# A change to a kernel

A Trainium2 kernel in Tile for eight cores. Each change is traced through the code before it is run; then its result is given, and at the end why.

## The inputs

From the reference program:

~~~python
kernel_name = 'mk_metaformer_d2_conv_nchw128_f904db'
~~~

The reference program's inputs, by name, type and shape, before any split over the cores:

~~~text
x: bfloat16 [32, 128, 32, 32]
L0_conv_gamma: bfloat16 [128]
L0_conv_beta: bfloat16 [128]
L0_conv_w_in: bfloat16 [256, 128]
L0_conv_b_in: bfloat16 [256]
L0_conv_w_ih: bfloat16 [512, 256]
L0_conv_b_ih: bfloat16 [512]
L0_conv_w_hh: bfloat16 [512, 512]
L0_conv_b_hh: bfloat16 [512]
L0_conv_w_out: bfloat16 [128, 512]
L0_conv_b_out: bfloat16 [128]
L0_ffn_router_w: bfloat16 [128, 8]
L0_ffn_router_b: bfloat16 [8]
L0_ffn_expert_w: bfloat16 [8, 128, 128]
L0_ffn_expert_b: bfloat16 [8, 128]
L1_conv_kernel: bfloat16 [128, 9, 1, 128]
L1_conv_bias: bfloat16 [128]
L1_ffn_W: bfloat16 [128, 128]
L1_ffn_V: bfloat16 [128, 128]
L1_ffn_gamma: bfloat16 [128]
L1_ffn_beta: bfloat16 [128]
~~~

## The kernel

This version passes the check below.

~~~python
from contextlib import ExitStack
import concourse.bass as bass
from concourse import mybir
from concourse.libnrt import PhysicalAddress, get_dma_mask_from_physical, logical_to_physical_core_id
from concourse.masks import make_identity
F32, F16, BF = mybir.dt.float32, mybir.dt.float16, mybir.dt.bfloat16
I32 = mybir.dt.int32
AF = mybir.ActivationFunctionType
ALU = mybir.AluOpType
AX = mybir.AxisListType
PSUM = bass.MemoryType.PSUM
GROUPS = [list(range(8))]
WARM = 28
WARM1 = 6
WARM_PE = 36
LATE = range(4, 8)
L, NC_ = 64, 64
TOL = 2.0 ** -7
SM = dict(gamma=0, beta=1, b_in=2, b_ih=4, b_hh=8, b_out=12, cb=13, g1=14, b1=15)
def input_shard_spec():
    return {"x": (("core_a", "core_b", "hbm"), None, None, None)}
def kernel(tc, ins, outs):
    nc = tc.nc
    mm, act, dve, pool = nc.tensor.matmul, nc.scalar.activation, nc.vector, nc.gpsimd
    out = outs[0]
    with tc.tile_pool(name="keep", bufs=1) as kp, tc.tile_pool(name="wk", bufs=2) as wk, \
            tc.tile_pool(name="pr", bufs=2, space=PSUM) as pr, tc.tile_pool(name="pw", bufs=4, space=PSUM) as pw:
        rnn_scope = ExitStack()
        rn = rnn_scope.enter_context(tc.tile_pool(name="rnn", bufs=1))
        dr = rnn_scope.enter_context(tc.tile_pool(name="dr", bufs=3, space=bass.MemoryType.DRAM))
        pre_scope = ExitStack()
        pre = pre_scope.enter_context(tc.tile_pool(name="pre", bufs=1))
        wide = [False, 0]
        def ps(long=False):
            if wide[0]:
                if long:
                    return pr.tile([128, 512], F32, name="accA")
                wide[1] += 1
                if wide[1] % 3 == 0:
                    return pr.tile([128, 512], F32, name="accB")
            return pw.tile([128, 512], F32, name="w")
        x_sb = kp.tile([128, 4096], BF, name="x_sb")
        for i in range(4):
            (nc.sync, nc.scalar)[i % 2].dma_start(out=x_sb[:, i * 1024:(i + 1) * 1024], in_=ins["x"][i].rearrange("c h w -> c (h w)"))
        idf = kp.tile([128, 128], F32, name="idf")
        make_identity(nc, idf[:])
        win_r = pre.tile([128, 2, 128], BF, name="win_r")
        nc.sync.dma_start(out=win_r[:], in_=ins["L0_conv_w_in"].rearrange("(m p) k -> p m k", p=128))
        wih_r = pre.tile([128, 4, 256], BF, name="wih_r")
        nc.scalar.dma_start(out=wih_r[:], in_=ins["L0_conv_w_ih"].rearrange("(m p) k -> p m k", p=128))
        wbig = pre.tile([128, 4, 512], BF, name="wbig")
        nc.sync.dma_start(out=wbig[:], in_=ins["L0_conv_w_hh"].rearrange("(m p) k -> p m k", p=128))
        smb = kp.tile([128, 16], BF, name="smb")
        for n_, (key, name, n) in enumerate((
                ("gamma", "L0_conv_gamma", 1), ("beta", "L0_conv_beta", 1), ("b_in", "L0_conv_b_in", 2),
                ("b_ih", "L0_conv_b_ih", 4), ("b_hh", "L0_conv_b_hh", 4), ("b_out", "L0_conv_b_out", 1),
                ("cb", "L1_conv_bias", 1), ("g1", "L1_ffn_gamma", 1), ("b1", "L1_ffn_beta", 1))):
            nc.sync.dma_start(out=smb[:, SM[key]:SM[key] + n], in_=ins[name].rearrange("(j p) -> p j", p=128))
        wout_r = kp.tile([128, 512], BF, name="wout_r")
        nc.sync.dma_start(out=wout_r[:], in_=ins["L0_conv_w_out"][:, :])
        rw = kp.tile([128, 8], BF, name="rw")
        nc.sync.dma_start(out=rw[:], in_=ins["L0_ffn_router_w"][:, :])
        rb1 = kp.tile([1, 8], BF, name="rb1")
        nc.sync.dma_start(out=rb1[:], in_=ins["L0_ffn_router_b"].rearrange("(o e) -> o e", o=1))
        ew = kp.tile([128, 8, 128], BF, name="ew")
        nc.sync.dma_start(out=ew[:], in_=ins["L0_ffn_expert_w"].rearrange("e d c -> d e c"))
        eb = kp.tile([128, 128], BF, name="eb")
        pool.memset(eb[:], 0.0)
        nc.sync.dma_start(out=eb[8:16, :], in_=ins["L0_ffn_expert_b"][:, :])
        ck = kp.tile([128, 9, 128], BF, name="ck")
        nc.sync.dma_start(out=ck[:], in_=ins["L1_conv_kernel"].rearrange("c k o d -> c (k o) d"))
        w1r = kp.tile([128, 128], BF, name="w1r")
        nc.sync.dma_start(out=w1r[:], in_=ins["L1_ffn_W"][:, :])
        v1r = kp.tile([128, 128], BF, name="v1r")
        nc.sync.dma_start(out=v1r[:], in_=ins["L1_ffn_V"][:, :])
        tch = kp.tile([128, 1], F32, name="tch")
        dve.memset(tch[:], 1.0)
        act(tch[:], tch[:], AF.Sqrt)
        one = kp.tile([128, 128], BF, name="one")
        dve.memset(one[:], 1.0)
        onef = kp.tile([128, 1], F32, name="onef")
        dve.memset(onef[:], 1.0)
        avg = kp.tile([128, 1], BF, name="avg")
        dve.memset(avg[:], 1.0 / 128)
        eps6 = kp.tile([128, 1], F32, name="eps6")
        dve.memset(eps6[:], 1e-6)
        nh = kp.tile([128, 32], F32, name="nh")
        dve.memset(nh[:], -0.5)
        idb = kp.tile([128, 128], BF, name="idb")
        idh = kp.tile([128, 128], F16, name="idh")
        cen = kp.tile([128, 128], BF, name="cen")
        dve.tensor_scalar(out=cen[:], in0=idf[:], scalar1=1.0 / 128, scalar2=None, op0=ALU.subtract)
        cenf = kp.tile([128, 128], F32, name="cenf")
        dve.tensor_scalar(out=cenf[:], in0=idf[:], scalar1=1.0 / 128, scalar2=None, op0=ALU.subtract)
        dve.tensor_copy(idb[:], idf[:])
        dve.tensor_copy(idh[:], idf[:])
        rbp = kp.tile([128, 4, 8], F32, name="rbp")
        for e in range(8):
            pool.memset(rbp[:, :, e:e + 1], -1e-6 * e)
        xg = rn.tile([128, 64, 4, 66], F16, name="xg")
        pool.memset(xg[:, :, :, 0:2], 0.0)
        gt = [kp.tile([128, 512], F16, name=f"gt{i}") for i in range(4)]
        for i in range(4):
            pool.memset(gt[i][:], 0.0)
        def center(xs, n, stat_rhs=None):
            pc = ps()
            mm(pc[:, 0:n], lhsT=cen[:], rhs=xs, start=True, stop=True)
            xc = wk.tile([128, 512], F16, name="xc", bufs=4)
            act(xc[:, 0:n], pc[:, 0:n], AF.Copy)
            yield 1
            sq = wk.tile([128, 512], BF, name="sq")
            act(sq[:, 0:n], pc[:, 0:n], AF.Square)
            yield 1
            pl = ps()
            plv = pl[:, 0:64].rearrange("p (j e) -> p j e", j=4)
            for j in range(n // 128):
                if stat_rhs is not None:
                    mm(plv[:, j, 0:8], lhsT=xc[:, j * 128:(j + 1) * 128], rhs=stat_rhs, start=True, stop=True)
                mm(plv[:, j, 8:9], lhsT=sq[:, j * 128:(j + 1) * 128], rhs=avg[:], start=True, stop=True)
            return xc, plv
        def rstd(plv, n, eps, dt):
            v = wk.tile([128, 4], F32, name="v4", bufs=4)
            j = n // 128
            act(v[:, 0:j], plv[:, 0:j, 8], AF.Copy, bias=eps)
            r = wk.tile([128, 4], dt, name="r4" + ("h" if dt == F16 else "f"), bufs=4)
            pool.tensor_tensor(out=r[:, 0:j], in0=v[:, 0:j], in1=nh[:, 0:j], op=ALU.pow)
            return r
        def spread(r, n=512, pr_=None):
            if pr_ is None:
                pr_ = ps()
            for j in range(n // 128):
                mm(pr_[:, j * 128:(j + 1) * 128], lhsT=r[:, j:j + 1].broadcast_to([128, 128]), rhs=idh[:], start=True, stop=True)
            return pr_
        ln0 = rn.tile([128, 64, 64], F16, name="ln0")
        sq0 = pre.tile([128, 8, 512], BF, name="sq0")
        r0 = kp.tile([128, 32], F16, name="r0")
        s0 = kp.tile([128, 32], F32, name="s0")
        bsum = kp.tile([128, 2, 8], F32, name="bsum")
        whh = kp.tile([128, 4, 512], BF, name="whh")
        wih = kp.tile([128, 2, 512], BF, name="wih")
        wou = kp.tile([128, 4, 128], BF, name="wou")
        win = kp.tile([128, 256], F32, name="win")
        wv1 = kp.tile([128, 2, 128], BF, name="wv1")
        w1T, v1T = wv1[:, 0, :], wv1[:, 1, :]
        pl0 = [pr.tile([128, 16], F32, name="accA"), pr.tile([128, 16], F32, name="accB")]
        dm = pr.tile([128, 128], F32, name="accB")
        def warm(k):
            for _ in range(k):
                mm(dm[:], lhsT=one[:], rhs=one[:], start=True, stop=True)
        def win_transpose():
            p = ps()
            for m in range(2):
                mm(p[:, m * 128:(m + 1) * 128], lhsT=win_r[:, m, :], rhs=idb[:], start=True, stop=True)
            dve.tensor_copy(win[:], p[:, 0:256])
        def transpose(w, k):
            p = ps()
            for m in range(4):
                mm(p[:, m * 128:(m + 1) * 128], lhsT=w[:, m, k * 128:(k + 1) * 128], rhs=idb[:], start=True, stop=True)
            return p
        def sqrts(h):
            sl = slice(16 * h, 16 * h + 16)
            act(s0[:, sl], pl0[h][:], AF.Sqrt, bias=eps6[:])
            with nc.allow_low_precision("fp16 is enough for a scale"):
                dve.reciprocal(out=r0[:, sl], in_=s0[:, sl])
        def variance(j):
            pc = ps()
            mm(pc[:], lhsT=cen[:], rhs=x_sb[:, j * 512:(j + 1) * 512], start=True, stop=True)
            act(sq0[:, j], pc[:], AF.Square)
        def varsum(j):
            for i in range(4):
                c = 4 * (j % 4) + i
                mm(pl0[j // 4][:, c:c + 1], lhsT=sq0[:, j, i * 128:(i + 1) * 128], rhs=avg[:], start=True, stop=True)
        def scale(j):
            pr_ = spread(r0[:, 4 * j:4 * j + 4])
            dve.scalar_tensor_tensor(out=ln0[:, :, 8 * j:8 * (j + 1)].rearrange("c p k -> c k p"),
                                     in0=pr_[:].rearrange("c (k p) -> c k p", p=64), scalar=1.0,
                                     in1=x_sb[:, j * 512:(j + 1) * 512].rearrange("c (k p) -> c k p", p=64),
                                     op0=ALU.mult, op1=ALU.mult, accum_out=bsum[:, 0, j:j + 1])
        def square(j):
            pc = ps()
            mm(pc[:], lhsT=cen[:], rhs=ln0[:, :, 8 * j:8 * j + 8], start=True, stop=True)
            jq = wk.tile([128, 512], BF, name="jk")
            act(jq[:], pc[:], AF.Square, accum_out=bsum[:, 1, j:j + 1])
        ENG = {mybir.EngineType.PE, mybir.EngineType.Activation, mybir.EngineType.DVE}
        order = ExitStack()
        order.enter_context(tc.manual_schedule(engines=ENG))
        warm(24)
        variance(0)
        variance(1)
        for j in range(2, 8):
            varsum(j - 2)
            variance(j)
            if j == 5:
                win_transpose()
                sqrts(0)
            warm(4)
        scale(0)
        scale(1)
        varsum(6)
        varsum(7)
        sqrts(1)
        for j in range(2, 8):
            scale(j)
            square(j - 2)
        square(6)
        square(7)
        psm = ps()
        mm(psm[:, 0:8], lhsT=cenf[:], rhs=bsum[:, 0, :], start=True, stop=True)
        part0 = kp.tile([128, 2], F32, name="part0")
        dve.tensor_reduce(out=part0[:, 0:1], in_=psm[:, 0:8], axis=AX.X, op=ALU.add)
        dve.tensor_reduce(out=part0[:, 1:2], in_=bsum[:, 1, :], axis=AX.X, op=ALU.add)
        sm = kp.tile([128, 16], F32, name="sm")
        dve.tensor_copy(sm[:], smb[:])
        bg = kp.tile([128, 4], F32, name="bg")
        dve.tensor_tensor(out=bg[:], in0=sm[:, 4:8], in1=sm[:, 8:12], op=ALU.add)
        for k in range(2):
            act(wih[:, k, :], transpose(wih_r, k)[:], AF.Copy)
        for k in range(2):
            act(whh[:, k, :], transpose(wbig, k)[:], AF.Copy)
        pw2 = transpose(wbig, 2)
        warm(24)
        act(tch[:], tch[:], AF.Tanh)
        def allreduce(part, tag, k=2):
            every = kp.tile([128, 8, k], F32, name="every" + tag)
            tot = kp.tile([128, k], F32, name="tot" + tag)
            with tc.collective(replica_groups=GROUPS, shared_outs=[every[:]], sems=1) as cc:
                (recv,) = cc.sems
                inc = cc.remote_dma_broadcast_einops(every[:], part[:], remote_sem=recv, repeat="R p f -> S p R f")
                cc.wait_inc(recv, inc, acquire=[every[:]])
            dve.tensor_reduce(out=tot[:], in_=every[:].rearrange("p r f -> p f r"), axis=AX.X, op=ALU.add)
            return tot
        def bn_affine(s1, s2, g, b, tag, now=None):
            mv = kp.tile([128, 6], F32, name="mv" + tag)
            n = 1.0 / 32768
            dve.scalar_tensor_tensor(out=mv[:, 2:3], in0=s1, scalar=n * n, in1=s1, op0=ALU.mult, op1=ALU.mult)
            dve.scalar_tensor_tensor(out=mv[:, 2:3], in0=s2, scalar=n, in1=mv[:, 2:3], op0=ALU.mult, op1=ALU.subtract)
            dve.tensor_scalar(out=mv[:, 2:3], in0=mv[:, 2:3], scalar1=0.0, scalar2=1e-5, op0=ALU.max, op1=ALU.add)
            pool.tensor_tensor(out=mv[:, 1:2], in0=mv[:, 2:3], in1=nh[:, 0:1], op=ALU.pow)
            if now:
                now(mv[:, 1:2])
            dve.tensor_scalar(out=mv[:, 4:5], in0=s1, scalar1=-n, scalar2=None, op0=ALU.mult)
            dve.tensor_tensor(out=mv[:, 3:4], in0=mv[:, 1:2], in1=g, op=ALU.mult)
            dve.scalar_tensor_tensor(out=mv[:, 5:6], in0=mv[:, 4:5], scalar=mv[:, 3:4], in1=b, op0=ALU.mult, op1=ALU.add)
            return mv[:, 3:4], mv[:, 5:6]
        wg = kp.tile([128, 256], F32, name="wg")
        dve.tensor_scalar(out=wg[:], in0=win[:], scalar1=sm[:, 0:1], scalar2=None, op0=ALU.mult)
        tot0 = allreduce(part0, "0")
        wa = kp.tile([128, 256], F16, name="wa")
        wz = kp.tile([128, 256], F16, name="wz")
        def weights0(r):
            dve.tensor_copy(whh[:, 2, :], pw2[:])
            dve.tensor_scalar(out=wa[:], in0=wg[:], scalar1=r, scalar2=None, op0=ALU.mult)
            pz0 = ps()
            mm(pz0[:, 0:256], lhsT=cen[:], rhs=wa[:], start=True, stop=True)
            act(wz[:, 0:128], pz0[:, 0:128], AF.Copy)
            act(wz[:, 128:256], pz0[:, 128:256], AF.Copy)
        a0, c0 = bn_affine(tot0[:, 0:1], tot0[:, 1:2], sm[:, 0:1], sm[:, 1:2], "0", weights0)
        pb = ps()
        for m in range(2):
            mm(pb[:, m:m + 1], lhsT=win[:, m * 128:(m + 1) * 128], rhs=c0, start=True, stop=True)
        bz = kp.tile([128, 2], F32, name="bz")
        dve.tensor_tensor(out=bz[:], in0=pb[:, 0:2], in1=sm[:, 2:4], op=ALU.add)
        dve.tensor_copy(whh[:, 3, :], transpose(wbig, 3)[:])
        def misc():
            p = ps()
            for k in range(4):
                mm(p[:, k * 128:(k + 1) * 128], lhsT=wout_r[:, k * 128:(k + 1) * 128], rhs=idb[:], start=True, stop=True)
            dve.tensor_copy(wou[:].rearrange("p a b -> p (a b)"), p[:])
            yield 1
            p = ps()
            mm(p[:, 256:384], lhsT=w1r[:], rhs=idb[:], start=True, stop=True)
            mm(p[:, 384:512], lhsT=v1r[:], rhs=idb[:], start=True, stop=True)
            dve.tensor_copy(wv1[:].rearrange("p a b -> p (a b)"), p[:, 256:512])
            yield 1
            prb = ps()
            mm(prb[:, 0:8], lhsT=one[0:1, :], rhs=rb1[:], start=True, stop=True)
            dve.tensor_tensor(out=rbp[:], in0=rbp[:], in1=prb[:, None, 0:8].broadcast_to([128, 4, 8]), op=ALU.add)
            yield 1
            pvv = ps()
            mm(pvv[:, 0:128], lhsT=v1r[:], rhs=v1r[:], start=True, stop=True)
            vab = wk.tile([128, 128], F32, name="vab")
            vrs = kp.tile([128, 1], F32, name="vrs")
            act(vab[:], pvv[:, 0:128], AF.Abs, accum_out=vrs[:])
            dve.tensor_scalar(out=bad[:, 0:1], in0=vrs[:], scalar1=1.21, scalar2=None, op0=ALU.is_gt)
        flg = kp.tile([1, 1], I32, name="flg")
        bad = kp.tile([128, 2], F32, name="bad")
        order.close()
        pre_scope.close()
        rn2 = rnn_scope.enter_context(tc.tile_pool(name="rnn2", bufs=1, reuse_waits="tile"))
        HA = rn2.tile([128, L, 2, NC_], F16, name="HA")
        HB = rn2.tile([128, L, 2, NC_], F16, name="HB")
        t2 = kp.tile([128, L, NC_], F16, name="t2")
        ln = kp.tile([128, L, NC_], F16, name="ln")
        order = ExitStack()
        order.enter_context(tc.manual_schedule(engines=ENG))
        hwA = [kp.tile([128, 2, NC_], F16, name=f"hwA{i}") for i in range(2)]
        hwB = [kp.tile([128, 2, NC_], F16, name=f"hwB{i}") for i in range(2)]
        def gates(p0, np_):
            n = 64 * np_
            inp = wk.tile([128, 2, 512], F16, name="inp")
            for m in range(2):
                pz = ps()
                mm(pz[:, 0:n], lhsT=wz[:, m * 128:(m + 1) * 128], rhs=ln0[:, p0:p0 + np_, :], start=True, stop=True)
                th = wk.tile([128, 512], F32, name="th")
                act(th[:, 0:n], pz[:, 0:n], AF.Tanh, bias=bz[:, m:m + 1])
                dve.scalar_tensor_tensor(out=inp[:, m, 0:n], in0=pz[:, 0:n], scalar=bz[:, m:m + 1], in1=th[:, 0:n],
                                         op0=ALU.add, op1=ALU.subtract)
                yield m + 1
            for m in range(4):
                pg = ps()
                for k in range(2):
                    mm(pg[:, 0:n], lhsT=wih[:, k, m * 128:(m + 1) * 128], rhs=inp[:, k, 0:n], start=k == 0, stop=k == 1)
                dst = xg[:, p0:p0 + np_, m, 2:66]
                src = pg[:, 0:n].rearrange("c (p k) -> c p k", p=np_)
                if m % 2 == 0:
                    act(dst, src, AF.Identity, bias=bg[:, m:m + 1])
                else:
                    dve.tensor_scalar(out=dst, in0=src, scalar1=bg[:, m:m + 1], scalar2=None, op0=ALU.add)
                if m % 2:
                    yield 1
        def step(p, shift, hin, hout):
            o = 1 if shift else 2
            g = xg[:, p, :, o:o + NC_]
            if hin is None:
                act(hout[0], g[:, 0:2, :], AF.Tanh)
                act(hout[1], g[:, 2:4, :], AF.Tanh)
                return
            acc = [pr.tile([128, 2, NC_], F32, name="accA"), pr.tile([128, 2, NC_], F32, name="accB")]
            for s in range(2):
                mm(acc[s][:], lhsT=idh[:], rhs=g[:, 2 * s:2 * s + 2, :], start=True, stop=False, skip_group_check=True)
            def w(k, m, last=False):
                mm(acc[m // 2][:, m % 2, :], lhsT=whh[:, k, m * 128:(m + 1) * 128], rhs=hin[k // 2][:, k % 2, :],
                   start=False, stop=last, skip_group_check=True)
            for k in range(2):
                for m in range(4):
                    w(k, m)
            for s in range(2):
                for k in (2, 3):
                    for m in (2 * s, 2 * s + 1):
                        w(k, m, k == 3)
                act(hout[s], acc[s][:], AF.Tanh)
        def post(p0, np_, by_dma, ig):
            P = slice(p0, p0 + np_)
            n, nj = 64 * np_, np_ // 2
            po = ps()
            for k in range(4):
                h = (HA if k < 2 else HB)[:, P, k % 2, :]
                mm(po[:, 0:n], lhsT=wou[:, k, :], rhs=h, start=k == 0, stop=k == 3)
                if k == 1:
                    yield 1
            t = wk.tile([128, 512], F16, name="t", bufs=4)
            dve.scalar_tensor_tensor(out=t[:, 0:n].rearrange("c (p k) -> c p k", p=np_), in0=po[:, 0:n].rearrange("c (p k) -> c p k", p=np_),
                                     scalar=sm[:, 12:13], in1=x_sb[:].rearrange("c (k p) -> c p k", p=L)[:, P, :],
                                     op0=ALU.add, op1=ALU.add)
            yield 2
            xc, plv = yield from center(t[:, 0:n], n, rw[:])
            rs = rstd(plv, n, 1e-5, F32)
            yield 2
            J = slice(0, nj)
            lg = wk.tile([128, 4, 8], F32, name="lg")
            dve.tensor_tensor(out=lg[:, J], in0=plv[:, J, 0:8], in1=rs[:, J, None].broadcast_to([128, nj, 8]), op=ALU.mult)
            dve.tensor_tensor(out=lg[:, J], in0=lg[:, J], in1=rbp[:, J], op=ALU.add)
            m8 = wk.tile([128, 4, 8], F32, name="m8")
            for j in range(nj):
                dve.max(m8[:, j, :], lg[:, j, :])
            s2 = wk.tile([128, 4, 1], F32, name="s2")
            dve.tensor_tensor(out=s2[:, J], in0=m8[:, J, 0:1], in1=m8[:, J, 1:2], op=ALU.add)
            u = wk.tile([128, 4, 8], F32, name="u")
            dve.scalar_tensor_tensor(out=u[:, J], in0=lg[:, J], scalar=2.0, in1=s2[:, J].broadcast_to([128, nj, 8]), op0=ALU.mult, op1=ALU.subtract)
            mk = wk.tile([128, 4, 8], F32, name="mk")
            dve.tensor_tensor(out=mk[:, J], in0=lg[:, J], in1=m8[:, J, 1:2].broadcast_to([128, nj, 8]), op=ALU.is_ge)
            mr = wk.tile([128, 4, 8], F32, name="mr")
            dve.tensor_tensor(out=mr[:, J], in0=mk[:, J], in1=rs[:, J, None].broadcast_to([128, nj, 8]), op=ALU.mult)
            yield 2
            act(u[:, J], u[:, J], AF.Sigmoid)
            gg = wk.tile([128, 4, 16], F16, name="gg", bufs=3)
            dve.tensor_tensor(out=gg[:, J, 0:8], in0=mr[:, J], in1=u[:, J], op=ALU.mult)
            dve.tensor_tensor(out=gg[:, J, 8:16], in0=mk[:, J], in1=u[:, J], op=ALU.mult)
            yield 2
            g16 = gt[ig]
            pt = ps()
            for j in range(nj):
                mm(pt[0:16, j * 128:(j + 1) * 128], lhsT=gg[:, j, :], rhs=idh[:], start=True, stop=True)
            act(g16[0:16, 0:n], pt[0:16, 0:n], AF.Copy)
            ga = wk.tile([128, 8, 512], F16, name="ga")
            for k, e in enumerate(by_dma):
                (nc.sync, nc.gpsimd)[k % 4 == 3].dma_start(out=ga[:, e, 0:n], in_=g16[e:e + 1, None, 0:n].broadcast_to([1, 128, n]))
            if len(by_dma) == 8:
                yield 4
            pes = [wk.tile([128, 512], F16, name=f"pe{e}") for e in range(8)]
            def experts(py, es, first=False):
                if first:
                    mm(py[:, 0:n], lhsT=eb[:], rhs=g16[:, 0:n], start=True, stop=False)
                for e in es:
                    mm(py[:, 0:n], lhsT=ew[:, e, :], rhs=pes[e][:, 0:n], start=False, stop=e == 7)
            py = None
            for e in range(0, 8, 2):
                pgs = []
                for e_ in (e, e + 1):
                    if e_ in by_dma:
                        g_ = ga[:, e_, 0:n]
                    else:
                        pg = ps()
                        for j in range(nj):
                            mm(pg[:, j * 128:(j + 1) * 128], lhsT=gg[:, j, e_:e_ + 1].broadcast_to([128, 128]), rhs=idh[:],
                               start=True, stop=True)
                        g_ = pg[:, 0:n]
                        if e_ % 2:
                            act(ga[:, e_, 0:n], g_, AF.Copy)
                            g_ = ga[:, e_, 0:n]
                    pgs.append(g_)
                for e_, g_ in zip((e, e + 1), pgs):
                    dve.tensor_tensor(out=pes[e_][:, 0:n], in0=g_, in1=xc[:, 0:n], op=ALU.mult)
                yield 1
                if e == 2:
                    py = ps(True)
                if e >= 2:
                    experts(py, (e - 2, e - 1), e == 2)
            experts(py, (6, 7))
            t2b = t2[:, P, :].rearrange("c p k -> c (p k)")
            dve.tensor_tensor(out=t2b, in0=py[:, 0:n], in1=t[:, 0:n], op=ALU.add)
            yield 2
            xc2, plv2 = yield from center(t2b, n)
            r2 = rstd(plv2, n, 1e-6, F16)
            yield 2
            pr2 = spread(r2, n)
            dve.tensor_tensor(out=ln[:, P, :].rearrange("c p k -> c (p k)"), in0=pr2[:, 0:n], in1=xc2[:, 0:n], op=ALU.mult)
        BLOCKS = {8: (0, 0), 16: (8, 1), 24: (16, 2), 32: (24, 3), 40: (32, 0), 48: (40, 1), 56: (48, 2), 60: (56, 3), 64: (60, 0)}
        slots = {}
        def run(gen, slot, at_most=None):
            slots.setdefault(slot, []).append(gen)
        def flush(slot):
            for gen in slots.pop(slot, ()):
                wait = next(gen, -1)
                if wait != -1:
                    run(gen, slot + (wait or 1))
        def zero_first(h):
            dve.memset(h.rearrange("p a (i k) -> p a i k", k=16)[:, :, :, 0:1], 0.0)
        g = gates(36, 2)
        next(g), next(g)
        warm(16)
        for _ in g:
            pass
        def first():
            for p0, np_, wait in ((38, 2, 0), (40, 4, 1), (44, 4, 2)):
                g = gates(p0, np_)
                next(g), next(g)
                yield wait
                next(g)
                if wait:
                    yield 1
                next(g)
                if p0 != 40:
                    yield 1
        f = first()
        next(f)
        run(f, 0)
        for p0, np_, at in ((48, 8, 6), (56, 8, 10), (0, 8, 14), (8, 8, 18), (16, 8, 23), (24, 8, 28), (32, 4, 34)):
            run(gates(p0, np_), at)
        run(misc(), 15)
        hin = None
        for i in range(WARM):
            hout = (hwA[i % 2][:], hwB[i % 2][:])
            step(L - WARM + i, True, hin, hout)
            hin = hout
            flush(i)
        h0 = (kp.tile([128, 2, NC_], F16, name="h0A"), kp.tile([128, 2, NC_], F16, name="h0B"))
        for s in range(2):
            dve.tensor_copy(h0[s][:], hin[s])
            zero_first(h0[s][:])
        guess = hin
        hin = (h0[0][:], h0[1][:])
        for p_ in range(L):
            hout = (HA[:, p_, :, :], HB[:, p_, :, :])
            step(p_, False, hin, hout)
            hin = hout
            if p_ + 1 in BLOCKS:
                b = BLOCKS[p_ + 1]
                run(post(b[0], p_ + 1 - b[0], range(8) if b[0] < 56 else LATE, b[1]), WARM + p_)
            if p_ < L - 1:
                flush(WARM + p_)
        order.close()
        wide[0] = True
        for i in range(WARM + L - 1, max(slots) + 60):
            flush(i)
        assert not slots
        wide[0] = False
        cbr = kp.tile([128, 128], BF, name="cbr")
        pool.memset(cbr[:], 0.0)
        nc.sync.dma_start(out=cbr[0:1, :], in_=ins["L1_conv_bias"].rearrange("(o c) -> o c", o=1))
        cin = [[kp.tile([128, 2, 40], BF, name=f"cin{g}{i}") for i in range(2)] for g in range(2)]
        for g in range(2):
            for i in range(2):
                pool.memset(cin[g][i][:], 0.0)
        x2 = kp.tile([128, 4, 1024], F16, name="x2")
        wxp = kp.tile([128, 4, 8 + 1024], F16, name="wxp")
        pool.memset(wxp[:, :, 0:8], 0.0)
        TAILS = {3: (0, 4), 7: (4, 4), 11: (8, 4), 15: (12, 4), 19: (16, 4), 23: (20, 4), **{r: (r - 1, 2) for r in (25, 27, 29, 31)}}
        w1s = kp.tile([128, len(TAILS)], F32, name="w1s")
        w2s = kp.tile([128, len(TAILS)], F32, name="w2s")
        def row(a, g, r):
            i = slice(2 * g, 2 * g + 2) if g is not None else slice(0, 4)
            return a[:, 32 * (r % 2):32 * (r % 2) + 32, :].rearrange("c p (i k) -> c i k p", k=16)[:, i, r // 2, :]
        ended = [0]
        xls = []
        def tail(r, nr, ib):
            n, last = 128 * nr, r >= 28
            pc = ps()
            mm(pc[:, 0:n], lhsT=cen[:], rhs=x2[:, :, r * 32:(r + nr) * 32], start=True, stop=True)
            xc = wk.tile([128, 512], F16, name="xc", bufs=4)
            sq = wk.tile([128, 512], BF, name="sq")
            if last:
                act(sq[:, 0:n], pc[:, 0:n], AF.Square)
                dve.tensor_copy(xc[:, 0:n], pc[:, 0:n])
            else:
                act(xc[:, 0:n], pc[:, 0:n], AF.Copy)
                yield 1
                act(sq[:, 0:n], pc[:, 0:n], AF.Square)
            yield 2
            pl = ps()[:, 0:64] if nr == 4 else pc[:, 256:320]
            plv = pl.rearrange("p (j e) -> p j e", j=4)
            for j in range(nr):
                mm(plv[:, j, 8:9], lhsT=sq[:, j * 128:(j + 1) * 128], rhs=avg[:], start=True, stop=True)
            rs = rstd(plv, n, 1e-5, F16)
            yield 3
            pr_ = spread(rs, n, None if nr == 4 else pc)
            yield 1
            xl = wk.tile([128, 512], F16, name="xl", bufs=5)
            xls.append(xl)
            for h in range(0, n, 256):
                dve.tensor_tensor(out=xl[:, h:h + 256], in0=pr_[:, h:h + 256], in1=xc[:, h:h + 256], op=ALU.mult)
                yield 1
            yield 1
            ended[0] += ended[0] > 0
            pq = pr.tile([128, 512], F32, name=("accA", "accB")[ended[0] % 2]) if ended[0] else ps()
            mm(pq[:, 0:n], lhsT=w1T, rhs=xl[:, 0:n], start=True, stop=True)
            wx, pqv = wxp[:, :, 8 + r * 32:8 + (r + nr) * 32], pq[:, 0:n].rearrange("c (i t) -> c i t", i=4)
            if r >= 16:
                dve.tensor_scalar(out=wx, in0=pqv, scalar1=1.0, scalar2=0.0, op0=ALU.mult, op1=ALU.add, accum_out=w1s[:, ib:ib + 1])
            else:
                act(wx, pqv, AF.Copy, accum_out=w1s[:, ib:ib + 1])
            yield 1
            jk = wk.tile([128, 512], BF, name="jk")
            act(jk[:, 0:n], pq[:, 0:n], AF.Square, accum_out=w2s[:, ib:ib + 1])
        def conv():
            with tc.manual_schedule(engines=ENG):
                for g in range(2):
                    dve.tensor_copy(cin[g][0][:, :, 4:36], row(ln, g, 0))
                for r in range(32):
                    pcv = [pr.tile([128, 2, 32], F32, name="accA" if g == 0 else "accB") for g in range(2)]
                    y = wk.tile([128, 4, 32], F16, name="y", bufs=6)
                    for g in range(2):
                        mm(pcv[g][:], lhsT=cbr[:], rhs=one[:, 0:64], start=True, stop=False)
                        for k in range(9):
                            mm(pcv[g][:], lhsT=ck[:, k, :], rhs=cin[g][r % 2][:, :, k:k + 32], start=False, stop=k == 8)
                        if r < 31:
                            dve.scalar_tensor_tensor(out=cin[g][(r + 1) % 2][:, :, 4:36], in0=pcv[g][:], scalar=0.0,
                                                     in1=row(ln, g, r + 1), op0=ALU.max, op1=ALU.add)
                        act(y[:, 2 * g:2 * g + 2, :], pcv[g][:], AF.Relu)
                    pool.tensor_tensor(out=x2[:, :, r * 32:(r + 1) * 32], in0=row(t2, None, r), in1=y[:], op=ALU.add)
                    if r in TAILS:
                        run(tail(*TAILS[r], list(TAILS).index(r)), r + (r < 30) + (r < 28))
                    if r < 31:
                        flush(r)
            ended[0] = 1
            for r in range(31, max(slots) + 20):
                flush(r)
            assert not slots
        slots = {}
        conv()
        df = kp.tile([128, 2, 2, NC_ - 1], F16, name="df")
        vm = kp.tile([128, 1], F32, name="vm")
        for s in range(2):
            dve.tensor_tensor(out=df[:, s], in0=guess[s][:, :, 1:NC_], in1=hin[s][:, :, 0:NC_ - 1], op=ALU.subtract)
        dve.tensor_reduce(out=vm[:], in_=df[:].rearrange("p a b c -> p (a b c)"), axis=AX.X, op=ALU.max, apply_absolute_value=True)
        dve.tensor_scalar(out=bad[:, 1:2], in0=vm[:], scalar1=TOL, scalar2=None, op0=ALU.is_le)
        dve.tensor_scalar(out=bad[:, 1:2], in0=bad[:, 1:2], scalar1=0.5, scalar2=None, op0=ALU.is_lt)
        ys = [kp.tile([128, 128], F16, name=f"ys{i}") for i in range(4)]
        for i in range(4):
            pool.memset(ys[i][:], 0.0)
        yw = [[kp.tile([128, 128], F16, name=f"yw{i}{j}") for j in range(2)] for i in range(4)]
        def vin(i, p, shift):
            o = (0 if shift else 8) + p
            pa = pr.tile([128, 128], F32, name="accA" if i == 0 else "accB") if i < 2 else ps()[:, 0:128]
            mm(pa[:], lhsT=idh[:], rhs=wxp[:, i, o:o + 1017:8], start=True, stop=False)
            return pa
        def vstep(pa, yin, yout):
            mm(pa[:], lhsT=v1T, rhs=yin, start=False, stop=True)
            act(yout, pa[:], AF.Sigmoid)
        def chain(i, ym, outb):
            cur = ys[i][:]
            steps = [(p, True) for p in range(8 - WARM1, 8)] + [(p, False) for p in range(8)]
            pa = vin(i, *steps[0])
            yield
            for n_, (p, shift) in enumerate(steps):
                y = yw[i][p % 2][:] if shift else ym[i][:, p, :]
                vstep(pa, cur, y)
                cur = y
                if p == 7 and shift:
                    dve.memset(cur[:, 0:1], 0.0)
                yield
                if n_ + 1 < len(steps):
                    pa = vin(i, *steps[n_ + 1])
                if not shift:
                    dve.tensor_tensor(out=outb[i][:, p::8], in0=x2[:, i, p::8], in1=cur, op=ALU.add)
                yield
        def norm1(tag):
            part1 = kp.tile([128, 3], F32, name="part1" + tag)
            dve.tensor_reduce(out=part1[:, 0:1], in_=w1s[:], axis=AX.X, op=ALU.add)
            dve.tensor_reduce(out=part1[:, 1:2], in_=w2s[:], axis=AX.X, op=ALU.add)
            dve.tensor_tensor(out=part1[:, 2:3], in0=bad[:, 0:1], in1=bad[:, 1:2], op=ALU.add)
            tot1 = allreduce(part1, "1" + tag, 3)
            a1, c1 = bn_affine(tot1[:, 0:1], tot1[:, 1:2], sm[:, 14:15], sm[:, 15:16], "1" + tag)
            for i in range(4):
                dve.tensor_scalar(out=wxp[:, i, 8:], in0=wxp[:, i, 8:], scalar1=a1, scalar2=c1, op0=ALU.mult, op1=ALU.add)
            return tot1
        dst = out.rearrange("(r i) c h w -> i c r (h w)", i=4)
        rnn_scope.close()
        with tc.tile_pool(name="l1", bufs=1) as l1:
            tot1 = norm1("")
            ym = [l1.tile([128, 8, 128], F16, name=f"ym{i}") for i in range(4)]
            outb = [l1.tile([128, 1024], BF, name=f"outb{i}") for i in range(4)]
            with tc.manual_schedule(engines={mybir.EngineType.PE, mybir.EngineType.Activation}):
                chains = [chain(i, ym, outb) for i in range(4)]
                pd = ps()
                for _ in range(WARM_PE):
                    mm(pd[:, 0:128], lhsT=w1T, rhs=xls[-1][:, 0:128], start=True, stop=True)
                next(chains[0]), next(chains[1])
                n_ = 0
                while chains:
                    at = chains[:2] + (chains[2 + n_ % 2:3 + n_ % 2] if n_ else [])
                    if n_ in (1, 2):
                        next(at[-1])
                    n_ += 1
                    for half in range(2):
                        for c_ in at:
                            if next(c_, -1) == -1 and c_ in chains:
                                chains.remove(c_)
                pf = ps()
                mm(pf[0:1, 0:1], lhsT=tot1[:, 2:3], rhs=onef[:], start=True, stop=True)
            dve.tensor_scalar(out=flg[:], in0=pf[0:1, 0:1], scalar1=0.5, scalar2=None, op0=ALU.is_gt)
            order = ExitStack()
            order.enter_context(tc.manual_schedule(engines={mybir.EngineType.SP, mybir.EngineType.Pool}))
            ev = [l1.tile([128, 7, 1024], BF, name=f"ev{i}") for i in range(4)]
            hear = l1.tile([128, 8, 2], F32, name="hear")
            pieces = [(i, p, p + n_) for i, n_ in ((0, 32), (1, 64), (2, 64), (3, 64)) for p in range(0, 128, n_)]
            pieces[2:4] = [(0, 64, 128)]
            nsem = len(pieces)
            with tc.collective(replica_groups=GROUPS, shared_outs=[e_[:] for e_ in ev] + [hear[:]], sems=nsem + 1) as cc:
                inc = cc.remote_dma_broadcast_einops(hear[:], bad[:], remote_sem=cc.sems[nsem], repeat="R p f -> S p R f")
                for arm in tc.SwitchCoreId([mybir.EngineType.Pool, mybir.EngineType.SP], n=128):
                    me, chip = arm.logical % 8, arm.logical - arm.logical % 8
                    cores = [PhysicalAddress.from_phys(logical_to_physical_core_id(chip + r, 0)) for r in range(8)]
                    masks = [get_dma_mask_from_physical(c_.phys, cores[0].phys) if r else 0 for r, c_ in enumerate(cores)]
                    if me:
                        for k, (i, p, q_) in enumerate(pieces):
                            cc.remote_dma(ev[i][p:q_, me - 1, :], outb[i][p:q_, :], remote_sem=cc.sems[k], pid=cores[0].pnc,
                                          routing_id=cores[0].rid, dma_engine_mask=masks[me])
                    else:
                        cc.wait_entry_barrier(synchronizes=[])
                        for k, (i, p, q_) in enumerate(pieces):
                            for o in {0: (0, 1), 5: (2, 3)}.get(k, ()):
                                (nc.sync, nc.gpsimd)[o % 2].dma_start(out=dst[o][:, 0, :], in_=outb[o][:])
                            cc.wait_inc(cc.sems[k], sum(m_.bit_count() for m_ in masks), acquire=[ev[i][p:q_]])
                            nc.sync.dma_start(out=dst[i][p:q_, 1:8, :], in_=ev[i][p:q_])
                cc.wait_inc(cc.sems[nsem], inc, acquire=[hear[:]])
        redo = nc.values_load(flg[:], min_val=0, max_val=1)
        order.close()
        with tc.If(redo > 0, preferred_fallthrough_block=False):
            with tc.tile_pool(name="fb", bufs=1) as fb:
                xg = fb.tile([128, 64, 4, 66], F16, name="xg2")
                pool.memset(xg[:, :, :, 0:2], 0.0)
                ln0 = fb.tile([128, 64, 64], F16, name="ln02")
                HA = fb.tile([128, L, 2, NC_], F16, name="HA2")
                HB = fb.tile([128, L, 2, NC_], F16, name="HB2")
                for j in range(8):
                    scale(j)
                for q_ in range(8):
                    for _ in gates(8 * q_, 8):
                        pass
                for s_ in range(2):
                    dve.memset((HA, HB)[s_][:, L - 1, :, :], 0.0)
                with tc.For_i(0, 16, 1):
                    for s_ in range(2):
                        dve.tensor_copy(h0[s_][:, :, 1:NC_], (HA, HB)[s_][:, L - 1, :, 0:NC_ - 1])
                        zero_first(h0[s_][:])
                    cur = (h0[0][:], h0[1][:])
                    for p_ in range(L):
                        ho = (HA[:, p_, :, :], HB[:, p_, :, :])
                        step(p_, False, cur, ho)
                        cur = ho
                for b in range(8):
                    for _ in post(8 * b, 8, (), b % 4):
                        pass
                conv()
            norm1("f")
            with tc.tile_pool(name="l1f", bufs=1) as l1:
                ym = [l1.tile([128, 8, 128], F16, name="ymf")] * 4
                outb = [l1.tile([128, 1024], BF, name=f"outbf{i}") for i in range(4)]
                ev = [l1.tile([128, 8, 1024], BF, name=f"evf{i}") for i in range(4)]
                for i in range(4):
                    with tc.For_i(0, 127, 1):
                        cur = ys[i][:]
                        for p_ in range(8):
                            vstep(vin(i, p_, False), cur, ym[i][:, p_, :])
                            cur = ym[i][:, p_, :]
                        dve.tensor_copy(ys[i][:, 1:128], ym[i][:, 7, 0:127])
                    dve.tensor_copy(yw[i][0][:, 1:128], ym[i][:, 7 - WARM1, 0:127])
                    dve.memset(yw[i][0][:, 0:1], 0.0)
                    dve.tensor_copy(ys[i][:], yw[i][0][:])
                    for _ in chain(i, ym, outb):
                        pass
                with tc.collective(replica_groups=GROUPS, shared_outs=[e_[:] for e_ in ev], sems=4) as cc:
                    incs = [cc.remote_dma_broadcast_einops(ev[i][:], outb[i][:], remote_sem=cc.sems[i], repeat="R p f -> S p R f")
                            for i in range(4)]
                    for i in range(4):
                        cc.wait_inc(cc.sems[i], incs[i], acquire=[ev[i][:]])
                for i in range(4):
                    nc.sync.dma_start(out=dst[i], in_=ev[i][:])
~~~

## The check

Each version is built for the chip and then run in the instruction-level simulator with its race detector on. The run must end, and the outputs must be finite and agree with the reference within bounds. A version can fail by a data race, a semaphore race, a deadlock, NaN or inf, wrong values, a read of memory that it has not written, or a refusal by the build. The simulator fills memory that was never written with NaN and refuses most reads of bytes that still belong to an earlier tile. Tile gives a tile its slot at its first write; tiles of one tag take their slots in the order in which the code first writes them, while other ready work may be reordered; a deadlock over slots is found when the kernel is built.

## Change 1, to the kernel above

~~~diff
--- before.py
+++ after.py
@@ -503,9 +503,12 @@
             return a[:, 32 * (r % 2):32 * (r % 2) + 32, :].rearrange("c p (i k) -> c i k p", k=16)[:, i, r // 2, :]
         ended = [0]
         xls = []
+        def free():
+            ended[0] += ended[0] > 0
+            return pr.tile([128, 512], F32, name=("accA", "accB")[ended[0] % 2]) if ended[0] else ps()
         def tail(r, nr, ib):
             n, last = 128 * nr, r >= 28
-            pc = ps()
+            pc = free()
             mm(pc[:, 0:n], lhsT=cen[:], rhs=x2[:, :, r * 32:(r + nr) * 32], start=True, stop=True)
             xc = wk.tile([128, 512], F16, name="xc", bufs=4)
             sq = wk.tile([128, 512], BF, name="sq")
@@ -531,8 +534,7 @@
                 dve.tensor_tensor(out=xl[:, h:h + 256], in0=pr_[:, h:h + 256], in1=xc[:, h:h + 256], op=ALU.mult)
                 yield 1
             yield 1
-            ended[0] += ended[0] > 0
-            pq = pr.tile([128, 512], F32, name=("accA", "accB")[ended[0] % 2]) if ended[0] else ps()
+            pq = free()
             mm(pq[:, 0:n], lhsT=w1T, rhs=xl[:, 0:n], start=True, stop=True)
             wx, pqv = wxp[:, :, 8 + r * 32:8 + (r + nr) * 32], pq[:, 0:n].rearrange("c (i t) -> c i t", i=4)
             if r >= 16:
@@ -543,6 +545,7 @@
             jk = wk.tile([128, 512], BF, name="jk")
             act(jk[:, 0:n], pq[:, 0:n], AF.Square, accum_out=w2s[:, ib:ib + 1])
         def conv():
+            ended[0] = 0
             with tc.manual_schedule(engines=ENG):
                 for g in range(2):
                     dve.tensor_copy(cin[g][0][:, :, 4:36], row(ln, g, 0))
~~~

### Trace

1. The diff, by hunk.
 - Hunk 1 adds `free()`: it bumps `ended[0]` if nonzero, then returns a `pr` tile tagged accA/accB, else `ps()`. `pc = ps()` in `tail` becomes `pc = free()`.
 - Hunk 2 replaces the two inline lines for `pq` by `free()`, the same text.
 - Hunk 3 puts `ended[0] = 0` at the head of `conv()`, which is called twice: on the main path and inside the `tc.If`.
 - Tags touched: accA and accB (2 banks each) and w (4 banks), 8 banks in all, unchanged. No semaphore, DMA or SBUF shape changes.

2. Which `pc` moves? Inside the row loop `ended[0]` is 0, so `free()` falls to `ps()`. Tails start at slot `r + (r < 30) + (r < 28)`: keys 3..23 at r+2, 25 at 27, 27 at 29, 29 at 30, 31 at 31. The loop flushes only `r < 31`, so only `tail(30, 2)` starts after `ended[0] = 1`. One `pc` per `conv()` changes tag.

3. The post-loop flush, run by hand from the yields.
 - `tail(16,4)` started at 21: 22, 24, 27, 28, 29, 30, then `pq` at 31.
 - `tail(20,4)` started at 25: 26, 28, spread at 31, `pq` at 35.
 - `tail(24,2)` started at 27: 28, 30, spread at 33, xl at 34, `pq` at 36.
 - `tail(26,2)`: `pq` at 38. `tail(28,2)`: 30, 32, 35, 36, 37, `pq` at 38.
 - `tail(30,2)`: `pc` at 31, statistics at 33, spread at 36, xl at 37, `pq` at 39.
 At slot 31 the list order is tail 20 (queued at 28), tail 16 (queued at 30), tail 30. So `ended` runs: pq16 = 2 accA, pc30 = 3 accB, pq20 = 4 accA, pq24 = 5 accB, then 38 gives 6 accA and 7 accB, and pq30 = 8 accA.

4. Can accB lock up? Its order is pcv row 30, pcv row 31, pc30, pq24, pq28. pc30 lives from 31 to the xl multiply at 37. pc30's first matmul reads `x2` row 31, which needs `y` from the Relu on pcv row 31; pc30 itself needs only one earlier accB bank, and row 30's is released by its own Relu and `cin` update. pq24 takes the other bank after row 31's readers. pq28 needs pq24 or pc30 back; pq24's readers are the `wx` write and the Square, neither of which needs pq28 or pc30. No cycle.

5. accA: pcv rows 30 and 31, pq16, pq20, pq26, pq30. Each `pq` is freed by its own two readers, and pq30 waits on tail 30's xl, which waits on nothing later in accA. The w tag loses one tile: pc24, pc26, pc28 and spread20 remain, which lightens it. The tail flush lies outside `tc.manual_schedule`, so it adds no fixed order either.

6. Is pc30 legal at its new home? The tile is `[128, 512]` F32, 2 KiB, one bank. `pc[:, 256:320]` and `spread(rs, n, pc)` over columns 0 to 255 fit. Every matmul there has `start=True, stop=True`, so nothing accumulates that another start could break; the Trainium skill's PSUM page says such a start clears written-bits over the bank, not data. The spread overwrites columns already read by Square and the `xc` copy; those belong to the same tile, so Tile orders them. A bank conflict with `pcv` would need a shared bank, and two live tiles never share one.

7. What does `ended[0] = 0` do in the fallback? Previously the counter stayed nonzero there, so loop `pq` tiles came from accA/accB. Now the second `conv()` takes them from w. Does w suffice under the manual order? `wide[0]` is False in both calls, `slots` is empty in both, so the traced sequence of tags equals the first call's, whose row loop is untouched by the change. Earlier w tiles are `post`'s, whose readers precede. Without the reset, a long-lived `pc` would sit between `pcv` rows; the reset prevents that.

8. Names: `ended` is bound before `free`, `conv` assigns an item rather than rebinding, and no other `free` exists. Later, `vin` for chains 0 and 1 takes accA and accB after pq28 and pq30; the chains already depend on `wxp` from those tails.

9. Weighing: the riskiest new access is pc30 holding an accB bank across slots 31 to 37 while pq24 and pq28 queue for the tag. It closes because pq24's bank is returned by `act(jk[:, 0:n], pq[:, 0:n], AF.Square, ...)` independently. Values are unchanged. The forecast is a pass.

Verdict before the run: it passes the check (chance of passing: 92 in 100).

### Result

The version passed the check.

## Why change 1 passed

A near version deadlocked:

~~~text
concourse.bass_interp.DeadlockException: Deadlock detected!
Tile accA_10639 (needed by I-10642, InstMatmult from kernel.py::555) is waiting for a slot of tag 'accA' (without tag= or offset=, a tile's tag is its name) of pool 'pr' (bufs=2); all of that tag's slots are held by accA_10555, accA_10633.
If the tiles on a line above must be live at the same time, raise bufs= for their tag or give some of them another tag.
Core 0, ins I-10643, InstMatmult from kernel.py::557 deadlocked waiting for instruction I-10642, InstMatmult from kernel.py::555 to start in instruction I-10643
[cut]
~~~

From that version to this one:

~~~diff
--- before.py
+++ after.py
@@ -546,4 +546,5 @@
             act(jk[:, 0:n], pq[:, 0:n], AF.Square, accum_out=w2s[:, ib:ib + 1])
         def conv():
+            ended[0] = 0
             with tc.manual_schedule(engines=ENG):
                 for g in range(2):
~~~

It holds because inside the row loop `free()` always falls through to `ps()`, so a tail's `pc` never sits in accA or accB among the `pcv` tiles. On the main path only `tail(30, 2)` takes its `pc` there, after the loop and outside `tc.manual_schedule`.

The weak place is the second `conv()` in the fallback. The first call leaves the counter at 8, and `ended[0] = 0` clears it. In the near version the count runs on. By the code, `tail(24, 2)` at slot 27 gets 18 (accA) and `tail(26, 2)` at slot 29 gets 20 (accA). With two rows the spread reuses `pc`, so the first keeps its bank until its multiply at slot 34. Row 30's accA `pcv` then finds both slots held. The spread that would help free the first lies after the loop, but it needs the statistics matmuls of slot 30, which stand behind row 30 in PE's fixed order.

The message shows that shape: `accA_10639` waits, and `accA_10555` and `accA_10633` hold the tag (likely those two `pc` tiles). The rule, from the code and the message: under a fixed engine order, a tile must not wait for a slot whose release needs a later instruction of that engine. Before the change only the briefly held `pq` shared these tags with `pcv` in the fallback's rows.

On a chip. No chip run of this version is shown, and a pass in the simulator leaves that open.

The trace in hindsight. The forecast was right. Step 7 decided it: the reset keeps "a long-lived `pc`" from between the `pcv` rows, which the near version's deadlock confirms, though the trace did not run the fallback without the reset.

Steps 4, 5, 8 and 9 misplace two tiles. Step 4 lists accB as "pc30, pq24, pq28" and step 5 lists accA as "pq16, pq20, pq26, pq30". Row 29 queues `tail(28, 2)` for slot 30 before `flush(29)` requeues `tail(26, 2)`, so at slot 38 pq28 comes first: pq28 is 6, accA, and pq26 is 7, accB. Step 8's "after pq28 and pq30" should read pq26 and pq30. In step 9 the tile that queues for accB with pq24 is pq26, not pq28. None of this changes the result. The pass settles the slot doubts of steps 4, 5 and 7.

To carry over. When a tile is moved to another PSUM tag by a trace-time counter, run every later call of the same function with the counter's leftover value, and check under a manual schedule that no slot's release lies behind the instruction waiting for it.
